# A change to a kernel

A Trainium2 kernel in raw Bass. Each change is traced through the code before it is run; then its result is given, and at the end why.

## The inputs

From the reference program:

~~~python
kernel_name = 'mk_flamingo_gated_d4_seqx_r4_8f46d0'
~~~

The reference program's inputs, by name, type and shape:

~~~text
x: float32 [4, 512, 256]
ctx_1024: float32 [4, 64, 256]
mask_Bx1xSxS2_if1: int32 [4, 1, 512, 64]
mask_Bx1xS2_if1: int32 [4, 1, 64]
g_xattn: float32 [4]
g_ffn: float32 [4]
L0_xattn_Wq: float32 [256, 256]
L0_xattn_Wk: float32 [256, 256]
L0_xattn_Wv: float32 [256, 256]
L0_xattn_Wo: float32 [256, 256]
L0_xattn_bo: float32 [256]
L0_ffn_gate_w: float32 [8, 256]
L0_ffn_we_gate: float32 [8, 256, 256]
L0_ffn_we_up: float32 [8, 256, 256]
L0_ffn_we_down: float32 [8, 256, 256]
L0_ffn_ws_gate: float32 [512, 256]
L0_ffn_ws_up: float32 [512, 256]
L0_ffn_ws_down: float32 [256, 512]
L1_xattn_in_proj_w: float32 [768, 256]
L1_xattn_in_proj_b: float32 [768]
L1_xattn_out_w: float32 [256, 256]
L1_xattn_out_b: float32 [256]
L1_ffn_w1: float32 [8, 704, 256]
L1_ffn_w2: float32 [8, 256, 704]
L1_ffn_w3: float32 [8, 704, 256]
L1_ffn_new_w1: float32 [1, 704, 256]
L1_ffn_new_w2: float32 [1, 256, 704]
L1_ffn_new_w3: float32 [1, 704, 256]
L1_ffn_gate_weight: float32 [8, 256]
L1_ffn_new_gate_weight: float32 [1, 256]
L1_ffn_gate_bias: float32 [1]
L2_xattn_Wq_c: float32 [256, 256]
L2_xattn_bq_c: float32 [256]
L2_xattn_Wk_s: float32 [256, 256]
L2_xattn_bk_s: float32 [256]
L2_xattn_Wv_s: float32 [256, 256]
L2_xattn_bv_s: float32 [256]
L2_xattn_Wq_s: float32 [256, 256]
L2_xattn_bq_s: float32 [256]
L2_xattn_Wk_c: float32 [256, 256]
L2_xattn_bk_c: float32 [256]
L2_xattn_Wv_c: float32 [256, 256]
L2_xattn_bv_c: float32 [256]
L2_xattn_Wg: float32 [256, 512]
L2_xattn_bg: float32 [256]
L2_ffn_norm_weight: float32 [256]
L2_ffn_router_weight: float32 [8, 256]
L2_ffn_gate_up_weight: float32 [8, 1408, 256]
L2_ffn_down_weight: float32 [8, 256, 704]
L2_ffn_residual_alpha: float32 []
L3_xattn_Wq: float32 [256, 256]
L3_xattn_bq: float32 [256]
L3_xattn_Wk: float32 [256, 256]
L3_xattn_bk: float32 [256]
L3_xattn_Wv: float32 [256, 256]
L3_xattn_bv: float32 [256]
L3_xattn_Wo: float32 [256, 256]
L3_xattn_bo: float32 [256]
L3_ffn_w_gate: int32 [768, 256]
L3_ffn_w_up: int32 [768, 256]
L3_ffn_w_down: int32 [256, 768]
~~~

## The kernel

This version passes the check below. Parts that the changes do not touch are left out, as marked.

~~~python
from contextlib import ExitStack
import concourse.bass as bass
from concourse import mybir
P = 128
F32 = mybir.dt.float32
F32R = mybir.dt.float32r
BF16 = mybir.dt.bfloat16
I32 = mybir.dt.int32
ALU = mybir.AluOpType
ACT = mybir.ActivationFunctionType
AX = mybir.AxisListType
B, S, D, SK = 4, 512, 256, 64
NT = B * S // P
TB = S // P
KC = D // P
LN_EPS = 1e-5
C_ID, C_TRI, C_ONE = 0, 128, 256
C_HB16 = 384
C_HB32 = 392
C_REV = 396
C_J = 405
C_WB = 445
C_CNT = 453
C_WBIAS = 501
C_INT = 549
NC = C_INT + 512
class Chain:
    def __init__(self, eng, sem):
        self.eng, self.sem, self.n = eng, sem, 0
    def add(self, ins):
        self.n += 1
        ins.then_inc(self.sem, 1)
    def wait(self):
        self.eng.wait_ge(self.sem, self.n)
    def link(self, ins):
        self.add(ins)
        self.wait()
class Core:
    def __init__(self, nc, ctx, ins, out):
        self.nc, self.ins, self.out, self.sems = nc, ins, out, []
        sb = lambda n, s, d=F32: ctx.enter_context(nc.sbuf_tensor(n, s, d))
# ... lines 42 to 53 left out
        self.ps = ctx.enter_context(nc.psum_tensor("ps", [P, 8, 512], F32))
        self.ident = self.cst[:, C_ID:C_ID + P]
        self.xs_dram = nc.dram_tensor("sorted_rows", (44 * P, D), F32).ap()
        self.y_dram = nc.dram_tensor("expert_rows", (44 * P, D), F32).ap()
        self.stored = nc.alloc_semaphore(name="output_stored")
        self.x_landed = [nc.alloc_semaphore(name=f"x_landed{b}") for b in range(B)]
    def load_x(self, eng, b):
        eng.dma_start(self.X[:, b * TB:(b + 1) * TB, :],
                      self.ins["x"][b * S:(b + 1) * S].rearrange("(t p) d -> p t d", p=P)).then_inc(self.x_landed[b], 16)
    def sem(self, name):
        self.sems.append(self.nc.alloc_semaphore(name=name))
        return self.sems[-1]
    def clear(self):
        self.nc.clear_and_free_semaphores(self.sems)
        self.nc.all_engine_barrier()
        self.sems = []
class Combine:
    DEPTH = 2 * TB
    def __init__(self, k, sb, sem):
        self.k, self.rows_valid = k, k.pending
        k.pending = 0
        self.rows = sb("gathered_rows", [P, self.DEPTH, 2, D])
        self.gathered = [sem(f"gathered{i}") for i in range(self.DEPTH)]
        self.first, self.added = sem("first_added"), sem("both_added")
    def pool_gather(self, pool, t):
        nc, k, i = self.k.nc, self.k, t % self.DEPTH
        if t >= self.DEPTH:
            pool.wait_ge(self.added, t - self.DEPTH + 1)
        for s in range(2):
            nc.gpsimd.indirect_dma_start(
                out=self.rows[:, i, s], out_offset=None, in_=k.y_dram[0:self.rows_valid],
                in_offset=bass.IndirectOffsetOnAxis(ap=k.slot[:, s, t:t + 1], axis=0)).then_inc(self.gathered[i], 16)
    def dve_add(self, dve, tiles):
        nc, k = self.k.nc, self.k
        for t in tiles:
            dve.wait_ge(self.gathered[t % self.DEPTH], 32 * (t // self.DEPTH + 1))
            nc.vector.scalar_tensor_tensor(k.X[:, t, :], self.rows[:, t % self.DEPTH, 0], k.wt[:, 0, t:t + 1],
                                           k.X[:, t, :], ALU.mult, ALU.add).then_inc(self.first, 1)
        for t in tiles:
            dve.wait_ge(self.first, t + 1)
            nc.vector.scalar_tensor_tensor(k.X[:, t, :], self.rows[:, t % self.DEPTH, 1], k.wt[:, 1, t:t + 1],
                                           k.X[:, t, :], ALU.mult, ALU.add).then_inc(self.added, 1)
class Norm:
# ... lines 97 to 105 left out
        self.step = sem(name + "_norm_step")
        self.xt_ready = sem(name + "_xt_ready")
# ... lines 108 to 115 left out
    def rsqrt(self, dve, v, y, t, hv, ti):
        nc, ch = self.k.nc, self.chain
        ch.add(nc.vector.tensor_scalar(hv, v, -0.5, None, ALU.mult))
        ch.link(nc.vector.tensor_scalar(ti, v.bitcast(I32), 1, None, ALU.logical_shift_right))
        ch.link(nc.vector.tensor_scalar(y.bitcast(I32), ti, -1.0, float(0x5F3759DF), ALU.mult, ALU.add))
        for _ in range(3):
            ch.link(nc.vector.tensor_tensor(t, y, y, ALU.mult))
            ch.link(nc.vector.tensor_tensor(t, t, hv, ALU.mult))
            ch.link(nc.vector.scalar_tensor_tensor(y, t, 1.5, y, ALU.add, ALU.mult))
    def pool_gather(self, pool, b):
        if self.combine:
            for t in range(b * TB, (b + 1) * TB):
                self.combine.pool_gather(pool, t)
# ... lines 129 to 141 left out
    def dve_rstd(self, dve, b, nb=1):
        nc, ch = self.k.nc, self.chain
        ch.wait()
        for t in range(b * TB, (b + nb) * TB):
            ch.add(nc.vector.bn_aggr(self.mv[:, t, :], self.st[:, t, :]))
        ch.wait()
        v = self.v[:, :, b * TB:(b + nb) * TB]
        ch.link(nc.vector.tensor_scalar(v[:, 0, :], self.mv[:, b * TB:(b + nb) * TB, 1], LN_EPS, None, ALU.add))
        self.rsqrt(dve, v[:, 0, :], v[:, 1, :], v[:, 2, :], v[:, 3, :], v[:, 4, :].bitcast(I32))
        dve.sem_inc(self.rstd_done, nb)
    def normalise(self, eng, t):
        k = self.k
        eng.tensor_scalar(k.XN[:, t, :], k.X[:, t, :], self.mv[:, t, 0:1], self.v[:, 1, t:t + 1],
                          ALU.subtract, ALU.mult).then_inc(self.normed, 1)
    def dve_norm(self, dve, b, nb=1):
        tiles = range(b * TB, (b + nb) * TB)
        self.dve_stats(dve, tiles)
        self.dve_rstd(dve, b, nb)
        for t in tiles:
            self.normalise(self.k.nc.vector, t)
    def pool_normalise(self, pool, b):
        pool.wait_ge(self.rstd_done, b + 1)
        for t in range(b * TB, (b + 1) * TB):
            self.normalise(self.k.nc.gpsimd, t)
    def pe_transpose(self, pe, b, bank):
        nc, k = self.k.nc, self.k
        if not self.reuse:
            pe.wait_ge(self.normed, TB * (b + 1))
        for c in range(KC):
            for i in range(TB):
                last = nc.tensor.transpose(k.ps[:, bank + c, i * P:(i + 1) * P],
                                           k.XN[:, b * TB + i, c * P:(c + 1) * P], k.ident)
        last.then_inc(self.xt_ready, 1)
    def act_evacuate(self, act, b, bank):
        nc, k = self.k.nc, self.k
        act.wait_ge(self.xt_ready, b + 1)
        dst = (self.xh if self.split else self.xf)[:, b % 2]
        nc.scalar.activation(dst, k.ps[:, bank:bank + KC, :], ACT.Copy).then_inc(self.xh_done, 1)
    def dve_low(self, dve, b, bank):
        nc, k = self.k.nc, self.k
        dve.wait_ge(self.xh_done, b + 1)
        nc.vector.tensor_tensor(self.xl[:, b % 2], k.ps[:, bank:bank + KC, :],
                                self.xh[:, b % 2].bitcast(F32), ALU.subtract).then_inc(self.xl_done, 1)
def matmul3(nc, out, lh, ll, rh, rl, start, stop):
    nc.tensor.matmul(out, ll, rh, start=start, stop=False)
    nc.tensor.matmul(out, lh, rl, start=False, stop=False)
    return nc.tensor.matmul(out, lh, rh, start=False, stop=stop)
# ... lines 189 to 194 left out
        def _(sp):
            sp.dma_start(k.cst[:], k.ins["cst"]).then_inc(loaded, 16)
            sp.dma_start(k.ctxT[:], k.ins["ctxT"]).then_inc(loaded, 16)
            k.load_x(sp, 0)
            sp.wait_ge(loaded, 32)
        @block.gpsimd
        def _(pool):
            pool.dma_start(k.graw[:, 0:4], k.ins["g_xattn"].unsqueeze(0).to_broadcast([P, 4])).then_inc(gates_loaded, 16)
            pool.dma_start(k.graw[:, 4:8], k.ins["g_ffn"].unsqueeze(0).to_broadcast([P, 4])).then_inc(gates_loaded, 16)
        @block.scalar
        def _(act):
            act.wait_ge(gates_loaded, 32)
            nc.scalar.activation(k.tg[:], k.graw[:], ACT.Tanh)
        @block.vector
        def _(dve):
            dve.wait_ge(loaded, 32)
            nc.vector.tensor_copy(k.idb[:], k.ident)
            nc.vector.tensor_copy(k.trib[:], k.cst[:, C_TRI:C_TRI + P])
            nc.vector.tensor_copy(k.oneb[:], k.cst[:, C_ONE:C_ONE + P])
def attention16(k, layer):
    nc, ps = k.nc, k.ps
# ... lines 216 to 218 left out
    with ExitStack() as ctx:
        sb = lambda n, s, d=F32: ctx.enter_context(nc.sbuf_tensor(f"{tag}_{n}", s, d))
        sem = lambda n: k.sem(f"{tag}_{n}")
        norm = Norm(k, sb, sem, "n", True, loading=not biased)
        W = sb("w", [P, 4, KC, D])
# ... lines 224 to 233 left out
        E = sb("e", [P, 2, 16, SK])
# ... lines 235 to 260 left out
        oth_done, otl_done, y_ready, y_done = sem("oth_done"), sem("otl_done"), sem("y_ready"), sem("y_done")
        bias_scaled, bias_added = sem("bias_scaled"), sem("bias_added")
        BT, BS, BP, BO = 0, 2, 4, 6
# ... lines 264 to 317 left out
            def queries(b):
                act.wait_ge(q_ready, b + 1)
                for c in range(KC):
                    if biased:
                        nc.scalar.activation(qT[:, b % 2, c], ps[:, BT + c, :], ACT.Identity,
                                             bias=bqk[:, 0, c:c + 1]).then_inc(q_done, 1)
                    else:
                        nc.scalar.activation(qT[:, b % 2, c], ps[:, BT + c, :], ACT.Copy).then_inc(q_done, 1)
# ... lines 326 to 347 left out
        def _(dve):
# ... lines 349 to 388 left out
            for i in range(NT + 2):
# ... lines 390 to 405 left out
                if 2 <= i:
                    u = i - 2
                    dve.wait_ge(y_ready, u + 1)
                    dve.wait_ge(bias_added, u + 1)
                    nc.vector.scalar_tensor_tensor(k.X[:, u, :], ps[:, BO + u % 2, D:2 * D], gate, k.X[:, u, :],
# ... lines 411 to 424 left out
        def _(pe):
# ... lines 426 to 443 left out
            def queries(b):
                pe.wait_ge(norm.xl_done, b + 1)
                if b == 0:
                    pe.wait_ge(wl_done, 1)
                for c in range(KC):
                    for j in range(KC):
                        last = matmul3(nc, ps[:, BT + c, :], wqh[:, j, c * P:(c + 1) * P], wql[:, j, c * P:(c + 1) * P],
                                       norm.xh[:, b % 2, j], norm.xl[:, b % 2, j], j == 0, j == KC - 1)
                last.then_inc(q_ready, 1)
            def scores(t):
                b = t // TB
                pe.wait_ge(q_done, KC * (b + 1))
                if t == 0:
                    pe.wait_ge(kbd_done, 2)
                    pe.wait_ge(dstep, 4 if not biased else 6)
                else:
                    pe.wait_ge(sub_done, t)
# ... lines 461 to 472 left out
            for i in range(NT + 2):
# ... lines 474 to 494 left out
                if 2 <= i:
# ... lines 496 to 499 left out
                    for j in range(KC):
                        last = matmul3(nc, ps[:, BO + u % 2, D:2 * D], oth[:, u % 2, j], otl[:, u % 2, j],
                                       woh[:, j], wol[:, j], j == 0, j == KC - 1)
                    last.then_inc(y_ready, 1)
                if 1 <= i <= NT:
                    u = i - 1
# ... lines 506 to 519 left out
def window_attention(k):
    nc, ps = k.nc, k.ps
    H, HD, WK = 8, 32, 12
    HW = H * WK
    gate = k.tg[:, 1:2]
    with ExitStack() as ctx:
        sb = lambda n, s, d=F32: ctx.enter_context(nc.sbuf_tensor(f"a1_{n}", s, d))
        sem = lambda n: k.sem(f"a1_{n}")
        norm = Norm(k, sb, sem, "n", True)
        W = sb("w", [P, 4, KC, D])
# ... lines 530 to 536 left out
        E = sb("e", [P, 2, TB * H, WK])
# ... lines 538 to 550 left out
        oth_done, otl_done, y_ready, y_done = sem("oth_done"), sem("otl_done"), sem("y_ready"), sem("y_done")
        bias_scaled, bias_added = sem("bias_scaled"), sem("bias_added")
        BT, BS, BP, BY, BO = 0, 2, 3, 4, 6
        block = ctx.enter_context(nc.Block())
        @block.sync
        def _(sp):
            sp.dma_start(W[:], k.ins["w_a1"]).then_inc(loaded, 16)
            sp.dma_start(brow[:], k.ins["bo_a1"].unsqueeze(0).to_broadcast([P, D])).then_inc(loaded, 16)
            sp.dma_start(bqk[:], k.ins["bqk_a1"]).then_inc(loaded, 16)
            sp.dma_start(bv[:], k.ins["bv_a1"].unsqueeze(0)).then_inc(loaded, 16)
            sp.wait_ge(loaded, 64)
        @block.gpsimd
        def _(pool):
            norm.pool_gather(pool, 0)
            norm.pool_gather(pool, 1)
            pool.wait_ge(loaded, 64)
            nc.gpsimd.tensor_scalar(brow[:], brow[:], gate, 0.0, ALU.mult, ALU.add).then_inc(bias_scaled, 1)
            pool.wait_ge(bias_scaled, 1)
            for b in range(B):
                for t in range(b * TB, (b + 1) * TB):
                    pool.wait_ge(norm.normed, t + 1)
                    nc.gpsimd.tensor_tensor(k.X[:, t, :], k.X[:, t, :], brow[:], ALU.add).then_inc(bias_added, 1)
                if b + 2 < B:
                    norm.pool_gather(pool, b + 2)
# ... lines 575 to 583 left out
            def queries(b):
                norm.act_evacuate(act, b, BT)
                act.wait_ge(q_ready, b + 1)
                for c in range(KC):
                    nc.scalar.activation(qT[:, b % 2, c], ps[:, BT + c, :], ACT.Identity,
                                         bias=bqk[:, 0, c:c + 1]).then_inc(q_done, 1)
# ... lines 590 to 600 left out
        def _(dve):
# ... lines 602 to 629 left out
            for b in range(B):
# ... lines 631 to 650 left out
                nc.vector.tensor_tensor(otl[:, b % 2], ps[:, BO:BO + KC, :], oth[:, b % 2].bitcast(F32),
                                        ALU.subtract).then_inc(otl_done, 1)
                dve.wait_ge(y_ready, b + 1)
                dve.wait_ge(bias_added, TB * (b + 1))
                xb = k.X[:, b * TB:(b + 1) * TB, :]
                nc.vector.scalar_tensor_tensor(xb, ps[:, BY:BY + 2, :].rearrange("p a (t d) -> p (a t) d", t=2), gate, xb,
                                               ALU.mult, ALU.add).then_inc(y_done, 1)
        @block.tensor
        def _(pe):
            pe.wait_ge(loaded, 64)
            pe.wait_ge(ctxw_done, 1)
            for c in range(KC):
                for j in range(KC):
                    last = nc.tensor.matmul(ps[:, BY + c, 0:B * WK].rearrange("p (b s) -> p b s", b=B),
                                            W[:, 1, j, c * P:(c + 1) * P], ctxw[:, j, :, 0, :],
                                            start=(j == 0), stop=(j == KC - 1))
            last.then_inc(k_ready, 1)
            norm.pe_transpose(pe, 0, BT)
            for b in range(B):
# ... lines 670 to 672 left out
                for j in range(KC):
                    nc.tensor.matmul(out, ctxw[:, j, b].rearrange("p h s -> p (h s)"), W[:, 2, j, :],
                                     start=(j == 0), stop=False)
                nc.tensor.matmul(out, k.cst[0:1, C_ONE:C_ONE + HW], bv[:], start=False, stop=True).then_inc(v_ready, 1)
            for i in range(B + 1):
                if i < B:
# ... lines 679 to 683 left out
                    for c in range(KC):
                        for j in range(KC):
                            last = matmul3(nc, ps[:, BT + c, :], wqh[:, j, c * P:(c + 1) * P],
                                           wql[:, j, c * P:(c + 1) * P], norm.xh[:, i % 2, j], norm.xl[:, i % 2, j],
                                           j == 0, j == KC - 1)
                    last.then_inc(q_ready, 1)
# ... lines 690 to 694 left out
                    for t in range(TB):
                        for c in range(KC):
                            at = t * HW + c * HW // 2
                            last = nc.tensor.matmul(ps[:, BS, at:at + HW // 2], qT[:, i % 2, c, t * P:(t + 1) * P],
                                                    kbd[:, c, i].rearrange("p h s -> p (h s)"), start=True, stop=True)
                    last.then_inc(s_ready, 1)
                if i >= 1:
# ... lines 702 to 715 left out
                    for c in range(KC):
                        last = nc.tensor.matmul(ps[:, BO + c, :],
                                                vbd[:, b].rearrange("p h d -> p (h d)")[:, c * P:(c + 1) * P],
                                                pT[:, b % 2], start=True, stop=True)
                    last.then_inc(ot_ready, 1)
                    pe.wait_ge(otl_done, b + 1)
# ... lines 722 to 726 left out
                    for t in range(TB):
                        for j in range(KC):
                            last = matmul3(nc, ps[:, BY + t // 2, (t % 2) * D:(t % 2 + 1) * D],
                                           oth[:, b % 2, j, t * P:(t + 1) * P], otl[:, b % 2, j, t * P:(t + 1) * P],
                                           woh[:, j], wol[:, j], j == 0, j == KC - 1)
                    last.then_inc(y_ready, 1)
def experts_ffn(k, layer):
    with ExitStack() as ctx:
        hid = 256 if layer == 0 else 704
        m = Experts(k, ctx, layer, 9 if layer == 1 else 8, hid)
        route(k, m)
        if layer == 0:
            dense_ffn(k, 0, m)
        run_experts(k, m)
    k.pending = m.tiles * P
class Experts:
    def __init__(self, k, ctx, layer, n, hid):
        nc = k.nc
        self.layer, self.n, self.hid = layer, n, hid
        self.tag = f"f{layer}"
        self.tiles = (B * S * 2 - n) // P + n
        self.halves = 2 if hid > 512 else 1
        self.hcols = hid // self.halves
        self.chunks = -(-hid // P)
        self.wcols = KC * 2 * hid + self.chunks * D
        sb = lambda n, s, d=F32: ctx.enter_context(nc.sbuf_tensor(f"{self.tag}_{n}", s, d))
        sem = lambda n: k.sem(f"{self.tag}_{n}")
# ... lines 754 to 757 left out
        self.raw = sb("raw", [P, 2, self.wcols])
        self.wh = sb("wh", [P, 2, self.wcols], F32R)
        self.wl = sb("wl", [P, 2, self.wcols], F32R)
        self.raw_landed = [sem("raw_landed0"), sem("raw_landed1")]
        self.slot_done, self.scattered = sem("slot_done"), sem("scattered")
        self.w_hi, self.w_ready = sem("weights_hi"), sem("weights_ready")
    def pool_scatter(self, k, pool):
        for s in range(2):
            pool.wait_ge(self.slot_done, s + 1)
            for t in range(NT):
                k.nc.gpsimd.indirect_dma_start(
                    out=k.xs_dram, out_offset=bass.IndirectOffsetOnAxis(ap=k.slot[:, s, t:t + 1], axis=0),
                    in_=k.XN[:, t, :], in_offset=None).then_inc(self.scattered, 16)
    def pool_load(self, k, e):
        k.nc.gpsimd.dma_start(self.raw[:, e % 2], k.ins[f"we_{self.tag}"][e]).then_inc(self.raw_landed[e % 2], 16)
    def pool_split(self, k, pool, e):
        nc, raw, b = k.nc, self.raw, e % 2
        pool.wait_ge(self.raw_landed[b], 16 * (e // 2 + 1))
        nc.gpsimd.tensor_scalar(self.wh[:, b], raw[:, b], 1.0, 0.0, ALU.mult, ALU.add).then_inc(self.w_hi, 1)
        pool.wait_ge(self.w_hi, e + 1)
        nc.gpsimd.tensor_tensor(self.wl[:, b], raw[:, b], self.wh[:, b].bitcast(F32),
                                ALU.subtract).then_inc(self.w_ready, 1)
def route(k, m):
    nc, ps, n, layer = k.nc, k.ps, m.n, m.layer
    with ExitStack() as ctx:
        sb = lambda n, s, d=F32: ctx.enter_context(nc.sbuf_tensor(f"r{layer}_{n}", s, d))
# ... lines 784 to 787 left out
        L, M = sb("L", [P, NT, n]), sb("M", [P, NT + 1, n], BF16)
        Q, R = sb("Q", [P, NT, n]), sb("R", [P, NT, n])
# ... lines 790 to 801 left out
        BT, BL, BC = (0, 4), 2, 3
        block = ctx.enter_context(nc.Block())
        @block.sync
        def _(sp):
            sp.dma_start(gate_w[:], k.ins[f"gate_f{layer}"]).then_inc(loaded, 16)
            if layer == 1:
                sp.dma_start(extra[:, 0:n], k.ins["gbias_f1"].unsqueeze(0).to_broadcast([P, n])).then_inc(loaded, 16)
            if layer == 2:
                sp.dma_start(extra[:, 0:D], k.ins["nw_f2"].unsqueeze(0).to_broadcast([P, D])).then_inc(loaded, 16)
                sp.dma_start(extra[:, D:D + 1], k.ins["alpha_f2"].unsqueeze(0).to_broadcast([P, 1])).then_inc(loaded, 16)
            sp.wait_ge(loaded, 16 * n_loads)
        @block.gpsimd
        def _(pool):
            pool.wait_ge(loaded, 16 * n_loads)
            m.pool_load(k, 0)
            m.pool_load(k, 1)
            m.pool_split(k, pool, 0)
            m.pool_split(k, pool, 1)
            if layer:
                m.pool_scatter(k, pool)
        @block.scalar
        def _(act):
            for b in range(B):
                if b >= 2:
                    act.wait_ge(xt_used, b - 1)
                norm.act_evacuate(act, b, BT[b % 2])
            act.wait_ge(exp_in, 1)
            nc.scalar.activation(L[:], L[:], ACT.Exp, scale=-1.0 if layer == 1 else 1.0).then_inc(exp_out, 1)
        @block.tensor
        def _(pe):
            def transpose(b):
                if b >= 2:
                    pe.wait_ge(norm.xh_done, b - 1)
                if layer == 2:
                    pe.wait_ge(rescaled, TB * (b + 1))
                norm.pe_transpose(pe, b, BT[b % 2])
# ... lines 838 to 851 left out
            nc.tensor.matmul(ps[:, BC, 0:(NT + 1) * n], k.trib[:], M[:].rearrange("p t e -> p (t e)"),
                             start=True, stop=False)
            for t in range(NT):
                out = ps[:, BC, (t + 1) * n:(NT + 1) * n].rearrange("p (t e) -> p t e", e=n)
# ... lines 856 to 859 left out
        def _(dve):
            ch = Chain(dve, dstep)
            norm.chain = Chain(dve, norm.step)
            for b in range(B):
                batch = range(b * TB, (b + 1) * TB)
# ... lines 865 to 868 left out
                norm.dve_rstd(dve, b)
                at = slice(b * TB, (b + 1) * TB)
                var, rstd, r = norm.mv[:, at, 1], norm.v[:, 1, at], rr[:, :, at]
                ch.link(nc.vector.tensor_tensor(r[:, 0], rstd, rstd, ALU.mult))
                ch.link(nc.vector.tensor_tensor(r[:, 0], r[:, 0], var, ALU.mult))
# ... lines 874 to 915 left out
            def choose(score, top, mask):
                ch.link(nc.vector.tensor_reduce(top, score, AX.X, ALU.max))
                ch.link(nc.vector.tensor_tensor(R[:], score, row(top), ALU.is_equal))
                ch.link(nc.vector.tensor_tensor(R[:], R[:], rev, ALU.mult))
                ch.link(nc.vector.tensor_reduce(v[:, 7], R[:], AX.X, ALU.max))
                ch.link(nc.vector.tensor_tensor(mask, R[:], row(v[:, 7]), ALU.is_equal))
# ... lines 922 to 960 left out
def run_experts(k, m):
    nc, ps, n = k.nc, k.ps, m.n
    NJ, NH, HC, NC_ = m.tiles, m.halves, m.hcols, m.chunks
    last_k = m.hid - (NC_ - 1) * P
    with ExitStack() as ctx:
        sb = lambda n, s, d=F32: ctx.enter_context(nc.sbuf_tensor(f"e{m.layer}_{n}", s, d))
        sem = lambda n: k.sem(f"e{m.layer}_{n}")
        xs = sb("xs", [P, 2, D])
        xh, xl = sb("xh", [P, 2, KC, P], F32R), sb("xl", [P, 2, KC, P], F32R)
        sg = sb("sg", [P, 2, HC])
        h = sb("h", [P, 2, m.hid])
        hth, htl = sb("hth", [P, 2, NC_, P], F32R), sb("htl", [P, 2, NC_, P], F32R)
        y = sb("y", [P, 2, D])
        buffer_free = sem("buffer_free")
        landed, stored = [sem("landed0"), sem("landed1")], [sem("stored0"), sem("stored1")]
        xt_ready, xh_done, xl_done = sem("xt_ready"), sem("xh_done"), sem("xl_done")
        g_ready, sg_done, h_done = sem("g_ready"), sem("sg_done"), sem("h_done")
        ht_ready, hth_done, htl_done = sem("ht_ready"), sem("hth_done"), sem("htl_done")
        y_ready, y_done = sem("y_ready"), sem("y_done")
        BG, BH, BX, BY = 0, 4, 6, 7
        gu = lambda w: w[:, :, 0:KC * 2 * m.hid].rearrange("p b (c f) -> p b c f", c=KC)
        dn = lambda w: w[:, :, KC * 2 * m.hid:].rearrange("p b (c f) -> p b c f", f=D)
        rounds = (NJ - 1) // 2
        rest = NJ - 1 - 2 * rounds
        xrows = k.xs_dram.rearrange("(j p) d -> p j d", p=P)
        yrows = k.y_dram.rearrange("(j p) d -> p j d", p=P)
        block = ctx.enter_context(nc.Block())
        @block.gpsimd
        def _(pool):
            m.pool_load(k, 2)
            m.pool_load(k, 3)
            for e in range(2, n):
                end = pool.value_load(m.done_at[0:1, e - 2:e - 1], min_val=1, max_val=NJ + 1)
                pool.wait_ge(y_ready, end)
                pool.sem_inc(buffer_free, 1)
                m.pool_split(k, pool, e)
                if e + 2 < n:
                    pool.wait_ge(m.w_ready, e + 1)
                    m.pool_load(k, e + 2)
        @block.sync
        def _(sp):
            for p in range(2):
                sp.sem_inc(stored[p], 16)
            sp.wait_ge(m.scattered, 2 * NT * 16)
            for j in range(2):
                sp.dma_start(xs[:, j], xrows[:, j]).then_inc(landed[j], 16)
            def step(j, p, load=True):
                if load:
                    sp.wait_ge(xt_ready, j + 1)
                    sp.dma_start(xs[:, p], xrows[:, bass.ds(j + 2, 1), :] .rearrange("p o d -> p (o d)")).then_inc(landed[p], 16)
                sp.wait_ge(y_done, j + 1)
                sp.dma_start(yrows[:, bass.ds(j, 1), :].rearrange("p o d -> p (o d)"), y[:, p]).then_inc(stored[p], 16)
            pairs = (NJ - 2) // 2
            with sp.Fori(0, 2 * pairs, 2) as j:
                for u in range(2):
                    step(j + u, u)
            for j in range(2 * pairs, NJ):
                step(j, j % 2, load=(j + 2 < NJ + 1 - rest))
            for p in range(2):
                sp.wait_ge(stored[p], 16 * ((NJ + 1 - p) // 2) + 16)
        @block.scalar
        def _(act):
            def x_high(j, p):
                act.wait_ge(xt_ready, j + 1)
                nc.scalar.activation(xh[:, p], ps[:, BX, 0:D].rearrange("p (c q) -> p c q", c=KC),
                                     ACT.Copy).then_inc(xh_done, 1)
            def silu(j, p):
                for i in range(NH):
                    g = NH * j + i
                    q = i if NH == 2 else p
                    act.wait_ge(g_ready, g + 1)
                    nc.scalar.activation(sg[:, q], ps[:, BG + 2 * q, 0:HC], ACT.Silu).then_inc(sg_done, 1)
            def output(j, p):
                act.wait_ge(y_ready, j + 2)
                act.wait_ge(stored[p], j // 2 * 16 + 16 if isinstance(j, int) else (j - p) * 8 + 16)
                nc.scalar.activation(y[:, p], ps[:, BY, 0:D], ACT.Copy).then_inc(y_done, 1)
            def h_high(j, p):
                act.wait_ge(ht_ready, j + 1)
                full = NC_ if last_k == P else NC_ - 1
                src = ps[:, BH:BH + 2, :].rearrange("p a (c q) -> p (a c) q", q=P)
                ins = nc.scalar.activation(hth[:, p, 0:full], src[:, 0:full], ACT.Copy)
                if full < NC_:
                    ins = nc.scalar.activation(hth[0:last_k, p, full], src[0:last_k, full], ACT.Copy)
                ins.then_inc(hth_done, 1)
            def step(j, p, more=True):
                silu(j, p)
                if more:
                    x_high(j + 1, 1 - p)
                if not isinstance(j, int) or j >= 1:
                    output(j - 1, 1 - p)
                h_high(j, p)
            x_high(0, 0)
            for j in range(1):
                step(0, 0)
            with act.Fori(1, 1 + 2 * rounds, 2) as j:
                for u in range(2):
                    step(j + u, 1 - u)
            if rest:
                step(NJ - 1, (NJ - 1) % 2, more=False)
            output(NJ - 1, (NJ - 1) % 2)
        @block.vector
        def _(dve):
            def x_low(j, p):
                dve.wait_ge(xh_done, j + 1)
                nc.vector.tensor_tensor(xl[:, p], ps[:, BX, 0:D].rearrange("p (c q) -> p c q", c=KC),
                                        xh[:, p].bitcast(F32), ALU.subtract).then_inc(xl_done, 1)
            def step(j, p, more=True):
                for i in range(NH):
                    q = i if NH == 2 else p
                    dve.wait_ge(sg_done, NH * j + i + 1)
                    nc.vector.tensor_tensor(h[:, p, i * HC:(i + 1) * HC], ps[:, BG + 2 * q + 1, 0:HC], sg[:, q],
                                            ALU.mult).then_inc(h_done, 1)
                if more:
                    x_low(j + 1, 1 - p)
                dve.wait_ge(hth_done, j + 1)
                full = NC_ if last_k == P else NC_ - 1
                src = ps[:, BH:BH + 2, :].rearrange("p a (c q) -> p (a c) q", q=P)
                ins = nc.vector.tensor_tensor(htl[:, p, 0:full], src[:, 0:full], hth[:, p, 0:full].bitcast(F32),
                                              ALU.subtract)
                if full < NC_:
                    ins = nc.vector.tensor_tensor(htl[0:last_k, p, full], src[0:last_k, full],
                                                  hth[0:last_k, p, full].bitcast(F32), ALU.subtract)
                ins.then_inc(htl_done, 1)
            x_low(0, 0)
            step(0, 0)
            with dve.Fori(1, 1 + 2 * rounds, 2) as j:
                for u in range(2):
                    step(j + u, 1 - u)
            if rest:
                step(NJ - 1, (NJ - 1) % 2, more=False)
        @block.tensor
        def _(pe):
            pe.sem_inc(y_ready, 1)
            def buffer(j):
                at = bass.ds(j, 1)
                return pe.value_load(m.buffer_of[0:1, at], min_val=0, max_val=1)
            def x_transpose(j, p):
                pe.wait_ge(landed[p], 16 * (j // 2 + 1) if isinstance(j, int) else (j - p) * 8 + 16)
                if not isinstance(j, int) or j >= 1:
                    pe.wait_ge(xl_done, j)
                for c in range(KC):
                    last = nc.tensor.transpose(ps[:, BX, c * P:(c + 1) * P], xs[:, p, c * P:(c + 1) * P], k.ident)
                last.then_inc(xt_ready, 1)
            def gate_up(j, p):
                e = pe.value_load(m.expert_of[0:1, bass.ds(j, 1)], min_val=0, max_val=n - 1)
                b = bass.ds(buffer(j), 1)
                pe.wait_ge(m.w_ready, e + 1)
                pe.wait_ge(xl_done, j + 1)
                for i in range(NH):
                    g = NH * j + i
                    q = i if NH == 2 else p
                    if not isinstance(j, int) or g >= 2:
                        pe.wait_ge(h_done, g - 1)
                    for s in range(2):
                        at = s * m.hid + i * HC
                        for c in range(KC):
                            last = matmul3(nc, ps[:, BG + 2 * q + s, 0:HC], xh[:, p, c], xl[:, p, c],
                                           gu(m.wh)[:, b, c, at:at + HC].rearrange("p o f -> p (o f)"),
                                           gu(m.wl)[:, b, c, at:at + HC].rearrange("p o f -> p (o f)"),
                                           c == 0, c == KC - 1)
                    last.then_inc(g_ready, 1)
            def down(j, p):
                b = bass.ds(buffer(j), 1)
                pe.wait_ge(htl_done, j + 1)
                if not isinstance(j, int) or j >= 1:
                    pe.wait_ge(y_done, j)
                for c in range(NC_):
                    r = P if c < NC_ - 1 else last_k
                    last = matmul3(nc, ps[:, BY, 0:D], hth[0:r, p, c], htl[0:r, p, c],
                                   dn(m.wh)[0:r, b, c].rearrange("p o f -> p (o f)"),
                                   dn(m.wl)[0:r, b, c].rearrange("p o f -> p (o f)"), c == 0, c == NC_ - 1)
                last.then_inc(y_ready, 1)
            def h_transpose(j, p):
                pe.wait_ge(h_done, NH * j + NH)
                if not isinstance(j, int) or j >= 1:
                    pe.wait_ge(htl_done, j)
                for c in range(NC_):
                    r = P if c < NC_ - 1 else last_k
                    last = nc.tensor.transpose(ps[0:r, BH + c // 4, (c % 4) * P:(c % 4 + 1) * P],
                                               h[:, p, c * P:c * P + r], k.ident)
                last.then_inc(ht_ready, 1)
            def step(j, p, more=True):
                gate_up(j, p)
                if more:
                    x_transpose(j + 1, 1 - p)
                if not isinstance(j, int) or j >= 1:
                    down(j - 1, 1 - p)
                h_transpose(j, p)
            x_transpose(0, 0)
            step(0, 0)
            with pe.Fori(1, 1 + 2 * rounds, 2) as j:
                for u in range(2):
                    step(j + u, 1 - u)
            if rest:
                step(NJ - 1, (NJ - 1) % 2, more=False)
            down(NJ - 1, (NJ - 1) % 2)
def dense_ffn(k, layer=3, m=None):
    nc, ps = k.nc, k.ps
    quantised = layer == 3
    hid = 768 if quantised else 512
    nch = hid // P
    gate = k.tg[:, 4 + layer:5 + layer]
    with ExitStack() as ctx:
        sb = lambda n, s, d=F32: ctx.enter_context(nc.sbuf_tensor(f"d{layer}_{n}", s, d))
        sem = lambda n: k.sem(f"d{layer}_{n}")
        norm = Norm(k, sb, sem, "n", True, reuse=not quantised)
        wgu, wdn = sb("wgu", [P, KC, 2 * hid]), sb("wdn", [P, nch, D])
        gh, gl = sb("gh", [P, KC, 2 * hid], F32R), sb("gl", [P, KC, 2 * hid], F32R)
        dh, dl = sb("dh", [P, nch, D], F32R), sb("dl", [P, nch, D], F32R)
        sg, h = sb("sg", [P, 2, S]), sb("h", [P, 2, S])
        hh, hl = sb("hh", [P, 2, nch, S], F32R), sb("hl", [P, 2, nch, S], F32R)
        loaded = [sem("loaded_gate_up"), sem("loaded_down")]
        stored = k.stored
        scaled, whi, wlo = sem("weights_scaled"), sem("weights_hi"), sem("weights_lo")
        g_ready, sg_done, h_done = sem("g_ready"), sem("sg_done"), sem("h_done")
        hh_done, hl_done, y_ready, y_done = sem("hh_done"), sem("hl_done"), sem("y_ready"), sem("y_done")
        BT, BG, BY = 0, 2, 6
        block = ctx.enter_context(nc.Block())
# ... lines 1179 to 1192 left out
        def weights_low(eng, i):
            w, hi, lo = ((wgu, gh, gl), (wdn, dh, dl))[i]
            eng.wait_ge(whi, i + 1)
            eng.tensor_tensor(lo[:], w[:], hi[:].bitcast(F32), ALU.subtract).then_inc(wlo, 1)
        def hidden_low(eng, g):
            b, c = g // nch, g % nch
            eng.wait_ge(hh_done, g + 1)
            eng.tensor_tensor(hl[:, b % 2, c], h[:, g % 2], hh[:, b % 2, c].bitcast(F32),
                              ALU.subtract).then_inc(hl_done, 1)
        @block.gpsimd
        def _(pool):
            if quantised:
                weights_low(nc.gpsimd, 0)
                weights_low(nc.gpsimd, 1)
                for g in range(B * nch):
                    hidden_low(nc.gpsimd, g)
            else:
                m.pool_scatter(k, pool)
        @block.scalar
        def _(act):
# ... lines 1213 to 1219 left out
            for g in range(B * nch + 1):
                if g < B * nch:
                    act.wait_ge(g_ready, g + 1)
                    if g >= 2:
                        act.wait_ge(h_done, g - 1)
                    nc.scalar.activation(sg[:, g % 2], ps[:, BG + 2 * (g % 2), :], ACT.Silu).then_inc(sg_done, 1)
                    if g % nch == 1 and g // nch + 1 < B:
                        norm.act_evacuate(act, g // nch + 1, BT)
                if g >= 1:
                    u = g - 1
                    act.wait_ge(h_done, u + 1)
                    nc.scalar.activation(hh[:, (u // nch) % 2, u % nch], h[:, u % 2], ACT.Copy).then_inc(hh_done, 1)
        @block.vector
        def _(dve):
# ... lines 1234 to 1240 left out
            norm.dve_low(dve, 0, BT)
            if not quantised:
                weights_low(nc.vector, 1)
            def outputs(b):
                for t in range(b * TB, (b + 1) * TB):
                    dve.wait_ge(y_ready, t + 1)
                    nc.vector.scalar_tensor_tensor(k.X[:, t, :], ps[:, BY + t % 2, 0:D], gate, k.X[:, t, :],
                                                   ALU.mult, ALU.add).then_inc(y_done, 1)
            for b in range(B):
                for c in range(nch):
                    g = b * nch + c
                    dve.wait_ge(sg_done, g + 1)
                    if g >= 2:
                        dve.wait_ge(hl_done, g - 1)
                    nc.vector.tensor_tensor(h[:, g % 2], ps[:, BG + 2 * (g % 2) + 1, :], sg[:, g % 2],
                                            ALU.mult).then_inc(h_done, 1)
                    if not quantised and g:
                        hidden_low(nc.vector, g - 1)
                    if quantised and c == 0 and b + 1 < B:
# ... lines 1260 to 1262 left out
                    if c == 1 and b >= 1:
                        outputs(b - 1)
            if not quantised:
                hidden_low(nc.vector, B * nch - 1)
            outputs(B - 1)
        @block.tensor
        def _(pe):
            def outputs(b):
                pe.wait_ge(hl_done, nch * (b + 1))
                pe.wait_ge(wlo, 2)
                for t in range(b * TB, (b + 1) * TB):
                    if t >= 2:
                        pe.wait_ge(y_done, t - 1)
                    q = slice((t % TB) * P, (t % TB + 1) * P)
                    for c in range(nch):
                        last = matmul3(nc, ps[:, BY + t % 2, 0:D], hh[:, b % 2, c, q], hl[:, b % 2, c, q],
                                       dh[:, c], dl[:, c], c == 0, c == nch - 1)
                    last.then_inc(y_ready, 1)
            norm.pe_transpose(pe, 0, BT)
            pe.wait_ge(wlo, 1)
            for b in range(B):
                pe.wait_ge(norm.xl_done, b + 1)
                for c in range(nch):
                    g = b * nch + c
                    if g >= 2:
                        pe.wait_ge(h_done, g - 1)
                    for s in range(2):
                        for j in range(KC):
                            at = slice(s * hid + c * P, s * hid + (c + 1) * P)
                            last = matmul3(nc, ps[:, BG + 2 * (g % 2) + s, :], gh[:, j, at], gl[:, j, at],
                                           norm.xh[:, b % 2, j], norm.xl[:, b % 2, j], j == 0, j == KC - 1)
                    last.then_inc(g_ready, 1)
                    if c == 0 and b + 1 < B:
                        norm.pe_transpose(pe, b + 1, BT)
# ... lines 1297 to 1299 left out
def two_way_attention(k):
    nc, ps = k.nc, k.ps
    gate = k.tg[:, 2:3]
    QC, KS, VS, QS, KCH, VC = range(6)
    with ExitStack() as ctx:
        sb = lambda n, s, d=F32: ctx.enter_context(nc.sbuf_tensor(f"a2_{n}", s, d))
        sem = lambda n: k.sem(f"a2_{n}")
        norm = Norm(k, sb, sem, "n", True)
        W = sb("w", [P, 6, KC, D])
        WG = sb("wg", [P, 4, D])
        Wh, Wl = sb("wh", [P, 3, KC, D], F32R), sb("wl", [P, 3, KC, D], F32R)
        bt = sb("bt", [P, 4, KC])
        br = sb("br", [1, 3 * D])
# ... lines 1313 to 1341 left out
        def _(sp):
            sp.dma_start(W[:], k.ins["w_a2"]).then_inc(loaded, 16)
            sp.dma_start(WG[:], k.ins["wg_a2"]).then_inc(loaded, 16)
            sp.dma_start(bt[:], k.ins["bt_a2"]).then_inc(loaded, 16)
            sp.dma_start(br[:], k.ins["br_a2"].unsqueeze(0)).then_inc(loaded, 16)
            sp.wait_ge(loaded, 64)
        @block.gpsimd
        def _(pool):
            norm.pool_gather(pool, 0)
            norm.pool_gather(pool, 1)
            for i, w in enumerate((QC, KCH, VC)):
                pool.wait_ge(whi, i + 1)
                nc.gpsimd.tensor_tensor(Wl[:, i], W[:, w], Wh[:, i].bitcast(F32), ALU.subtract).then_inc(wl_done, 1)
            norm.pool_gather(pool, 2)
            norm.pool_gather(pool, 3)
# ... lines 1357 to 1445 left out
        def _(pe):
# ... lines 1447 to 1456 left out
            for b in range(B):
# ... lines 1458 to 1462 left out
                nc.tensor.matmul(ps[0:SK, 6 + b % 2, 0:D], ones[:, 0:SK], br[:, 0:D], start=False,
                                 stop=True).then_inc(vs_ready, 1)
            def project(i, b):
                for c in range(KC):
                    for j in range(KC):
                        last = matmul3(nc, ps[:, c, :], Wh[:, i, j, c * P:(c + 1) * P], Wl[:, i, j, c * P:(c + 1) * P],
                                       norm.xh[:, b % 2, j], norm.xl[:, b % 2, j], j == 0, j == KC - 1)
                return last
            for b in range(B):
# ... lines 1472 to 1530 left out
                for i in range(TB):
# ... lines 1532 to 1541 left out
                    nc.tensor.matmul(ps[:, 7, 0:D], p1T[:, q], vs[:, b], start=True, stop=True)
                    nc.tensor.matmul(ps[:, 7, D:2 * D], interp[:, q], s2c[:], start=True, stop=True).then_inc(mix_ready, 1)
STAGES = [
    lambda k: attention16(k, 0), lambda k: experts_ffn(k, 0), window_attention, lambda k: experts_ffn(k, 1),
    two_way_attention, lambda k: experts_ffn(k, 2), lambda k: attention16(k, 3), dense_ffn,
]
def build(nc, ins, out):
    with ExitStack() as ctx:
        k = Core(nc, ctx, ins, out)
        prologue(k)
        for stage in STAGES:
            k.clear()
            stage(k)
# ... lines 1555 to 1611 left out
    def experts(gate, up, down):
        n, hid, _ = gate.shape
        gu = np.concatenate([gate, up], 1).transpose(0, 2, 1).reshape(n, KC, P, 2 * hid).transpose(0, 2, 1, 3)
        chunks = -(-hid // P)
        dn = np.zeros((n, chunks * P, D), np.float32)
        dn[:, :hid] = down.transpose(0, 2, 1)
        dn = dn.reshape(n, chunks, P, D).transpose(0, 2, 1, 3)
        return np.concatenate([gu.reshape(n, P, -1), dn.reshape(n, P, -1)], 2)
# ... lines 1620 to 1636 left out
def kernel(**inputs):
    import concourse.bacc as bacc
    from concourse.bass_utils import run_bass_kernel_spmd
    nc = bacc.Bacc("TRN2", target_bir_lowering=False, num_devices=1)
    arrays = _arrays(inputs)
    aps = {n: nc.dram_tensor(f"in_{n}", v.shape, mybir.dt.from_np(v.dtype), kind="ExternalInput").ap()
           for n, v in arrays.items()}
    out = nc.dram_tensor("out_x", (B * S, D), F32, kind="ExternalOutput").ap()
    build(nc, aps, out)
    r = run_bass_kernel_spmd(nc, [{f"in_{n}": v for n, v in arrays.items()}], core_ids=[0])
    return r.results[0]["out_x"].reshape(B, S, D)
~~~

## The check

Each version is built for the chip and then run in the instruction-level simulator with its race detector on. The run must end, and the outputs must be finite and agree with the reference within bounds. A version can fail by a data race, a semaphore race, a deadlock, NaN or inf, wrong values, a read of memory that it has not written, or a refusal by the build. The simulator fills memory that was never written with NaN and refuses most reads of bytes that still belong to an earlier tile.

## Change 1, to the kernel above

~~~diff
--- before.py
+++ after.py
@@ -1004,18 +1004,23 @@
             sp.wait_ge(m.scattered, 2 * NT * 16)
             for j in range(2):
                 sp.dma_start(xs[:, j], xrows[:, j]).then_inc(landed[j], 16)
-            def step(j, p, load=True):
-                if load:
-                    sp.wait_ge(xt_ready, j + 1)
-                    sp.dma_start(xs[:, p], xrows[:, bass.ds(j + 2, 1), :] .rearrange("p o d -> p (o d)")).then_inc(landed[p], 16)
+            def load(j, p):
+                sp.wait_ge(xt_ready, j - 1)
+                sp.dma_start(xs[:, p], xrows[:, bass.ds(j, 1), :].rearrange("p o d -> p (o d)")).then_inc(landed[p], 16)
+            def store(j, p):
                 sp.wait_ge(y_done, j + 1)
                 sp.dma_start(yrows[:, bass.ds(j, 1), :].rearrange("p o d -> p (o d)"), y[:, p]).then_inc(stored[p], 16)
-            pairs = (NJ - 2) // 2
+            load(2, 0)
+            load(3, 1)
+            pairs = (NJ - 4) // 2
             with sp.Fori(0, 2 * pairs, 2) as j:
                 for u in range(2):
-                    step(j + u, u)
+                    load(j + (4 + u), u)
+                    store(j + u, u)
             for j in range(2 * pairs, NJ):
-                step(j, j % 2, load=(j + 2 < NJ + 1 - rest))
+                if j + 4 < NJ + 1 - rest:
+                    load(j + 4, j % 2)
+                store(j, j % 2)
             for p in range(2):
                 sp.wait_ge(stored[p], 16 * ((NJ + 1 - p) // 2) + 16)
         @block.scalar
@@ -1101,35 +1106,42 @@
                 for c in range(KC):
                     last = nc.tensor.transpose(ps[:, BX, c * P:(c + 1) * P], xs[:, p, c * P:(c + 1) * P], k.ident)
                 last.then_inc(xt_ready, 1)
+            def either(b, program):
+                with pe.If(b == 0):
+                    program(0)
+                with pe.Else():
+                    program(1)
             def gate_up(j, p):
                 e = pe.value_load(m.expert_of[0:1, bass.ds(j, 1)], min_val=0, max_val=n - 1)
-                b = bass.ds(buffer(j), 1)
+                b = buffer(j)
                 pe.wait_ge(m.w_ready, e + 1)
                 pe.wait_ge(xl_done, j + 1)
-                for i in range(NH):
-                    g = NH * j + i
-                    q = i if NH == 2 else p
-                    if not isinstance(j, int) or g >= 2:
-                        pe.wait_ge(h_done, g - 1)
-                    for s in range(2):
-                        at = s * m.hid + i * HC
-                        for c in range(KC):
-                            last = matmul3(nc, ps[:, BG + 2 * q + s, 0:HC], xh[:, p, c], xl[:, p, c],
-                                           gu(m.wh)[:, b, c, at:at + HC].rearrange("p o f -> p (o f)"),
-                                           gu(m.wl)[:, b, c, at:at + HC].rearrange("p o f -> p (o f)"),
-                                           c == 0, c == KC - 1)
-                    last.then_inc(g_ready, 1)
+                def program(b):
+                    for i in range(NH):
+                        g = NH * j + i
+                        q = i if NH == 2 else p
+                        if not isinstance(j, int) or g >= 2:
+                            pe.wait_ge(h_done, g - 1)
+                        for s in range(2):
+                            at = s * m.hid + i * HC
+                            for c in range(KC):
+                                last = matmul3(nc, ps[:, BG + 2 * q + s, 0:HC], xh[:, p, c], xl[:, p, c],
+                                               gu(m.wh)[:, b, c, at:at + HC], gu(m.wl)[:, b, c, at:at + HC],
+                                               c == 0, c == KC - 1)
+                        last.then_inc(g_ready, 1)
+                either(b, program)
             def down(j, p):
-                b = bass.ds(buffer(j), 1)
+                b = buffer(j)
                 pe.wait_ge(htl_done, j + 1)
                 if not isinstance(j, int) or j >= 1:
                     pe.wait_ge(y_done, j)
-                for c in range(NC_):
-                    r = P if c < NC_ - 1 else last_k
-                    last = matmul3(nc, ps[:, BY, 0:D], hth[0:r, p, c], htl[0:r, p, c],
-                                   dn(m.wh)[0:r, b, c].rearrange("p o f -> p (o f)"),
-                                   dn(m.wl)[0:r, b, c].rearrange("p o f -> p (o f)"), c == 0, c == NC_ - 1)
-                last.then_inc(y_ready, 1)
+                def program(b):
+                    for c in range(NC_):
+                        r = P if c < NC_ - 1 else last_k
+                        last = matmul3(nc, ps[:, BY, 0:D], hth[0:r, p, c], htl[0:r, p, c], dn(m.wh)[0:r, b, c],
+                                       dn(m.wl)[0:r, b, c], c == 0, c == NC_ - 1)
+                    last.then_inc(y_ready, 1)
+                either(b, program)
             def h_transpose(j, p):
                 pe.wait_ge(h_done, NH * j + NH)
                 if not isinstance(j, int) or j >= 1:
~~~

### Trace

1. The diff, hunk by hunk.
   - SP in `run_experts`: `step` splits into `load(j, p)` and `store(j, p)`. It touches `xs[:, p]`, `xrows`, `landed[p]`, `xt_ready`, `y_done`, `yrows`, `y[:, p]` and `stored[p]`.
   - SP: `load(2, 0)` and `load(3, 1)` are hoisted. `pairs` becomes `(NJ - 4) // 2`. The loop body loads tile j+4+u and stores tile j+u, and the tail loads while `j + 4 < NJ + 1 - rest`.
   - PE: a helper `either(b, program)` adds `pe.If(b == 0)` and `pe.Else()`.
   - PE `gate_up`: the buffer index into `m.wh`/`m.wl` becomes a Python int 0 or 1 in each branch. The `h_done` waits and `g_ready` increments move inside the branches.
   - PE `down`: the same, with bank BY and `y_ready`. The `w_ready`, `xl_done`, `htl_done` and `y_done` waits stay outside.

2. Tile counts. `self.tiles = (B * S * 2 - n) // P + n`. For n=8: 4088 // 128 = 31, so NJ=39. For n=9: 4087 // 128 = 31, so NJ=40. With `rounds = (NJ - 1) // 2`, NJ=39 gives rounds 19 and rest 0, and NJ=40 gives rounds 19 and rest 1.

3. Is the set of loaded tiles the same, each in the right slot?
   - Before, NJ=39: pairs 18, j 0..35 loads 2..37, and the tail loads 38 and 39. NJ=40: pairs 19, j 0..37 loads 2..39, and tail j=38 tests 40 < 40 and stops.
   - After, NJ=39: pairs 17, j 0..33 loads 4..37. Tail j=34 tests 38 < 40 and loads 38 into slot 0; j=35 loads 39 into slot 1; j=36 tests 40 < 40 and stops. After, NJ=40: pairs 18, j 0..35 loads 4..39, and tail j=36 stops.
   - With the explicit loads of 0, 1, 2 and 3, both versions load 0..39 exactly once. Tile parity equals the slot each time. Tile 39 for NJ=39 is the extra one that `x_transpose(39, 1)` in the last `more=True` step consumes; it lies inside the 44 tiles of `xs_dram`. Stores cover 0..33 plus 34..38, or 0..35 plus 36..39, so the closing `stored` waits keep their values.

4. Can a load overwrite `xs[:, p]` before its old tile is read? `load(j, p)` waits `xt_ready >= j - 1`. The k-th transpose raises the count to k+1, so j-1 means tile j-2 has been transposed.
   - Tile 2: wait 1, tile 0 read. Tile 3: wait 2, tile 1 read. Tile 4: wait 3, tile 2 read. Tile 20: wait 19, tile 18 read. Tile 39: wait 38, tile 37 read.
   - The old `xt_ready >= j + 1` for tile j+2 is the same number. The increment sits on the last transpose of the tile, and the Trainium skill's PSUM page states that matmuls complete in program order with engine-attached increments firing on completion. The slot is therefore free.

5. Can two DMAs in flight share `landed[p]`? The Trainium skill's DMA page warns that partial counts of a later DMA can satisfy a wait meant for an earlier one. Load 4 is issued only after transpose 2, which itself waited `landed[0] >= (2 - 0) * 8 + 16 = 32`, that is tiles 0 and 2 complete. Load 5 likewise follows transpose 3, which waited `landed[1] >= (3 - 1) * 8 + 16 = 32`. At most one DMA per `landed` semaphore is outstanding. The same holds for `stored[p]`: output j waits for store j-2 in full before `y_done` lets store j go.

6. Does placing load j+4 ahead of store j close a cycle on the SP queue?
   - First trip: load 4 needs transpose 2, which PE issues in `step(1)` after `gate_up(1)` and before `down(0)`. Transpose 2 needs tile 2 landed (hoisted, needs transpose 0) and `xl_done >= 2`. `xl_done` 2 needs `x_low(1)`, from `x_high(1)`, which ACT runs in step 0 before any output. Nothing there waits for store 0.
   - Middle trip: load j+4 needs transpose j+2, in PE step j+1. PE reaches it after `down(j-1)` of step j, which waits `y_done >= j-1`, that is output j-2. Output j-2 waits for store j-4, already issued earlier on SP. `x_high(j+1)`, needed for the `xl_done` count, is ACT step j, after output j-2 of step j-1. Output j-2 again needs only store j-4.
   - Store j needs output j, which needs `down(j)`, issued after transpose j+2 anyway. The load's wait is always met before the store's, so the new order holds back no store.
   - Tail, NJ=39: load 39 waits transpose 37, then store 35 waits `y_done >= 36`; later stores have no load. No cycle is found.

7. The hoisted prefix: `load(3, 1)` waits `xt_ready >= 2`, from `x_transpose(1)` in PE `step(0, 0)` after `gate_up(0)`. That needs `w_ready >= e+1` and `xl_done >= 1`. Weights for experts 0 and 1 are split in `route`, and later ones by Pool on `y_ready`. For `gate_up(0)`, none of these depends on SP beyond tiles 0 and 1. The prefix completes.

8. Does the branch select the bytes the dynamic slice selected? `buffer_of` is loaded with `min_val=0, max_val=1`. Value 0 runs `program(0)`, value 1 runs `program(1)`; before, `bass.ds(b, 1)` picked the same index. With an int index, `gu(m.wh)[:, b, c, at:at + HC]` drops both middle dims and is `[P, HC]`, the shape the removed `rearrange("p o f -> p (o f)")` produced with o=1. `dn(m.wh)[0:r, b, c]` is `[r, D]`, with r up to 128 and `last_k` on the final chunk (64 for hid 704). Operands remain float32r in SBUF with output in one PSUM bank.

9. Are increments doubled or lost? Each branch holds the full set: NH `g_ready` increments in `gate_up` and one `y_ready` in `down`. Exactly one branch executes, so counts per tile stay NH and 1. The `h_done` waits use `g = NH * j + i`; for int j the guard `g >= 2` skips small values, and for loop j the expression g-1 is unchanged. Accumulation groups begin and end inside one branch: `c == 0` to `KC - 1`, and `c == 0` to `NC_ - 1`. No group spans the join.

10. Are the closures sound? `program(b)` binds its own b, shadowing the register value; `j`, `p` and `HC` are read only, and `last` is local and used within its branch. `either` is defined before `step` calls it.

11. Weight-buffer lifetime. Pool overwrites buffer e%2 only after `y_ready >= end`, and the `y_ready` increment still sits on the last matmul of `down` in either branch. `w_ready >= e + 1` still precedes the branch in `gate_up`, and `down` follows its tile's gate and up on the same queue. The ordering is intact.

12. Is the branch form accepted? `b == 0` on a loaded register value and a following `pe.Else()` are new in the printed lines. Conditional blocks exist in the language, with an Else directly following its If, which is how they stand here. The exact engine-level spelling is builder behaviour on which the Trainium skill does not say; nothing printed contradicts it.

13. Weighing. No fault was found in slot reuse, semaphore counts, queue order, tail bounds or branch contents. The riskiest new access is the prefetch `load(j + (4 + u), u)` into a slot two tiles old; `sp.wait_ge(xt_ready, j - 1)` closes it. The remaining doubt is the build's acceptance of the branch. The forecast is that the version passes.

Verdict before the run: it passes the check (chance of passing: 86 in 100).

### Result

The version passed the check.

## Why change 1 passed

A near version deadlocked:

~~~text
DeadlockException: Deadlock detected!
simulate(): machine quiescent with 8 timeline(s) still parked — deadlock:
  The program has branches, so an instruction said to be still to come may never run.
  Core 0: PE is stuck at I-3118 (EventSemaphore, just before kernel.py:1107): e0_landed1 (Sem145) is 304 and must be >= 320. Everything found on this core that adds to it has run; SP I-2770 (DMACopy, kernel.py:1009) is the last in program order.
  Core 0: ACT is stuck at I-2834 (Activation, kernel.py:1030): e0_xt_ready (Sem148) is 39 and must be >= 40. PE I-3019 (Matmult, kernel.py:1107) adds 1 on each pass of its loop, and PE is stuck in that loop at I-3118; 1 more instruction would add to it.
[cut]
~~~

From that version to this one:

~~~diff
--- before.py
+++ after.py
@@ -1019,5 +1019,5 @@
                     store(j + u, u)
             for j in range(2 * pairs, NJ):
-                if j + 4 < NJ:
+                if j + 4 < NJ + 1 - rest:
                     load(j + 4, j % 2)
                 store(j, j % 2)
~~~

The easiest place to break is the tail of the SP loop, because the transposes reach one tile past the expert tiles when `rest` is 0. For layer 0, `NJ` is 39, `rounds` is 19 and `rest` is 0. The last trip of the PE loop runs `step(38, 0)` with `more=True`, so it calls `x_transpose(39, 1)`, which waits for `landed[1]` to reach (39 - 1) * 8 + 16 = 320.

The line that meets this wait is `if j + 4 < NJ + 1 - rest:`. The SP loop loads tiles 4 to 37. In the tail, j=34 loads 38 and j=35 loads 39, since 39 < 40. Slot 1 then gets the odd tiles 1 to 39, which is 20 loads and 320.

The near version has `if j + 4 < NJ:`. At j=35 it tests 39 < 39 and issues no load. Slot 1 gets tiles 1 to 37, which is 19 loads and 304. The message prints exactly that: `e0_landed1 (Sem145) is 304 and must be >= 320`, with everything that adds to it already run. ACT is stuck for `e0_xt_ready` 40 at 39 as a consequence: it is `x_high(39, 1)`, waiting for the transpose that PE cannot issue. The rule, that a wait needs enough increments, comes from the code's counts and the message.

The trace in hindsight. The forecast was right. Step 3 decided it: it counted tiles 0 to 39 as loaded once each, put tile 39 in slot 1 at j=35, and named `x_transpose(39, 1)` as the reader, which is the wait that the near version starves. Steps 4 to 7 recount correctly: load j waits for transpose j-2, and no load holds back a store that it needs. Step 13 ranked the slot reuse as the riskiest access, yet the near run shows the tail bound as a real edge as well. Step 12 left open whether the builder accepts the branch; the pass settles that for the build and the simulator. A run on the chip: not run.

To carry over. When a prefetch distance in a split producer loop changes, recount the producer's tail against the consumer's last wait for each parity of the tile count, including the extra tile that a consumer loop without a remainder step still asks for.
